# A change to a kernel

A Trainium2 kernel in raw Bass. Each change is traced through the code before it is run; then its result is given, and at the end why.

## The inputs

From the reference program:

~~~python
kernel_name = 'mk_audio_tower_d1_tok_audfeat512_r4_2a58a2'
~~~

The reference program's inputs, by name, type and shape:

~~~text
x: float32 [128, 750, 32]
L0_tok_W: float32 [512, 128]
L0_tok_b: float32 [128]
L0_attn_Wq: float32 [8, 128, 64]
L0_attn_Wk: float32 [8, 128, 64]
L0_attn_Wv: float32 [8, 128, 128]
L0_attn_Wlt: float32 [1024, 128]
L0_ffn_Wr: float32 [128, 8]
L0_ffn_br: float32 [8]
L0_ffn_W1: float32 [8, 128, 512]
L0_ffn_b1: float32 [8, 512]
L0_ffn_W2: float32 [8, 512, 128]
L0_ffn_b2: float32 [8, 128]
~~~

## The kernel

This version passes the check below. Parts that the changes do not touch are left out, as marked.

~~~python
from contextlib import ExitStack
import concourse.bass as bass
from concourse import mybir
ALU = mybir.AluOpType
ACT = mybir.ActivationFunctionType
F32 = mybir.dt.float32
F32R = mybir.dt.float32r
I32 = mybir.dt.int32
AX_X = mybir.AxisListType.X
P = 128
B, L, FEAT = 128, 750, 32
PATCH, STRIDE = 16, 8
S = (L - PATCH) // STRIDE + 1
D = 128
H, E = 8, 64
NE, FF = 8, 512
FC = FF // P
EPS = 1e-5
T = B * S
ROW = STRIDE * FEAT
NROW = S + 1
KC = ROW // P
GB = 4
NG = B // GB
GT = GB * S
HH = H // 2
UN = 2 * GB
WARM = 4
LAG_S, LAG_T, LAG_TK, LAG_M, LAG_V = 1, 2, 3, 4, 8
CT = 512
NCH = T // CT
RT = CT // P
NT = T // P
TURNS = 4
# ... lines 35 to 40 stand in the diff
ROOM = T + TT
TILES = 2 * T // TT + NE - 1
SPARE_ROW = NE * ROOM
SPARE = NE - 1
SORTED_ROWS = SPARE_ROW + SPARE * TT
CEIL = -(-SPARE * TR * ROWW // D)
Y_ROWS = 2 * T + (NE + SPARE) * TT
FIN = 8
FIRST = 4
OUTS = 4
MOST = T // TT
XRING = 6
WRING = 3
W1B = 2 * FF
WB = FC * 2 * D
SETUP = 9
REST = TILES - NE
TABLE_SET = 7
assert 2 * T % TT == 0 and T % CT == 0 and GT <= 512 and HH * S == GT and H * S * D == S * H * D
def at_least(eng, sem, value):
    if isinstance(value, int) and value <= 0:
        return
    eng.wait_ge(sem, value)
# ... lines 64 to 68 left out
def prepared(g, k):
    return UN * (g - 1) + k - 3 if isinstance(g, int) and g < WARM else -1
def exists(g):
    return not isinstance(g, int) or 0 <= g < NG
def build(nc, x, tok_w, tok_b, wq, wk, wv, wlt, wr, br, w1, b1, w2, b2, out):
    ax_dram = nc.dram_tensor("ax_scratch", (T * H * D,), F32, kind="Internal").ap()
    h_dram = nc.dram_tensor("h_scratch", (D, T), F32, kind="Internal").ap()
    sorted_dram = nc.dram_tensor("sorted_scratch", (SORTED_ROWS, ROWW), F32, kind="Internal").ap()
    y_dram = nc.dram_tensor("y_scratch", (Y_ROWS, D), F32, kind="Internal").ap()
    ax_in = ax_dram.rearrange("(b f h i) -> b f h i", f=D, h=H, i=S)
    ax_rows = ax_dram.rearrange("(t c) -> t c", c=H * D)
    x_rows = x.rearrange("b l f -> b (l f)")
    with ExitStack() as ctx, nc.allow_non_contiguous_dma("biases once"):
        def sb(name, shape, dt=F32, stack=ctx):
            return stack.enter_context(nc.sbuf_tensor(name, shape, dt))
        def sem(name):
            return ctx.enter_context(nc.semaphore(name))
        ident = sb("ident", [P, P])
        center = sb("center", [P, P])
        average = sb("average", [P, 1])
        ones = sb("ones", [P, P])
        before = sb("before", [P, P])
        closing = ExitStack()
        outs = sb("outs", [P, OUTS, RT, D], stack=closing)
        closing.close()
        osb = [outs[:, s] for s in range(OUTS)]
        wlt_h = sb("wlt_h", [P, AC, D], F32R)
        wlt_l = sb("wlt_l", [P, AC, D], F32R)
        wlt_f = sb("wlt_f", [P, AC - HL, D])
        w1s = sb("w1s", [D, NE, W1B], F32R)
        loading = ExitStack()
        w2room = sb("w2room", [P, NE, WB], stack=loading)
        loading.close()
        w2s = sb("w2s", [P, NE, WB], F32R)
# ... lines 103 to 109 stand in the diff
        power = sb("power", [P, GB])
        rank = sb("rank", [P, RT, NE])
        hidden = ExitStack()
        hid_h = sb("hid_h", [P, FC, TT], F32R, stack=hidden)
        hid_l = sb("hid_l", [P, FC, TT], F32R, stack=hidden)
        hidden.close()
        arow0 = sb("arow0", [P, RT, H * D])
        raw = arow0[:].rearrange("p r n -> p (r n)")
        hch0 = sb("hch0", [D, CT])
        first = ExitStack()
        tokw = sb("tokw", [P, 2 * KC, D], stack=first)
        tokb = sb("tokb", [D, 1], stack=first)
        pair_h = sb("pair_h", [D, H, D], F32R, stack=first)
        pair_l = sb("pair_l", [D, H, D], F32R, stack=first)
        wv_h = sb("wv_h", [D, H, D], F32R, stack=first)
        wv_l = sb("wv_l", [D, H, D], F32R, stack=first)
        w1last_b = sb("w1last_b", [P, NE // 2 * FF], stack=first)
        xin = sb("xin", [NROW, 2, GB, ROW], stack=first)
# ... lines 128 to 154 left out
        val = sb("val", [D, 2, GB, HH, S], stack=first)
        w1last_a = w2room[:].rearrange("p e n -> p (e n)")[:, 2 * H * GT:2 * H * GT + NE // 2 * FF]
        w1last = (w1last_a, w1last_b[:])
        wv_raw = val[:].rearrange("d a b h i -> d (a b h i)")[:, 0:H * D].rearrange("d (h f) -> d h f", h=H)
        first.close()
        h1tok = sb("h1tok", [P, NT, D])
        padi = sb("padi", [1, NE], I32)
        whosei = sb("whosei", [1, TILES], I32)
        wherei = sb("wherei", [1, TILES], I32)
        ready = sb("ready", [1, 2], I32)
        fillers = sb("fillers", [1, 2])
        real = sb("real", [1, 2], I32)
        second = ExitStack()
        arow = [arow0, sb("arow1", [P, RT, H * D], stack=second)]
        hch = [hch0, sb("hch1", [D, CT], stack=second)]
        aT_h = sb("aT_h", [P, TURNS, CT], F32R, stack=second)
        aT_l = sb("aT_l", [P, TURNS, CT], F32R, stack=second)
        aT_f = sb("aT_f", [P, AC - HL, CT], stack=second)
        h1 = sb("h1", [D, 2, CT], stack=second)
        square = sb("square", [P, RT, D], stack=second)
        sb("behind_tiles", [P, 1072], stack=second)
        lean = sb("lean", [P, RT], stack=second)
        varB = sb("varB", [P, RT], stack=second)
        rstdB = sb("rstdB", [P, 2, RT], stack=second)
        shift = sb("shift", [P, 2, RT], stack=second)
        lg = sb("lg", [P, RT, NE], stack=second)
        eq = sb("eq", [P, RT, NE], stack=second)
        key = sb("key", [P, RT, NE], stack=second)
        one = sb("one", [P, 2, RT, NE], stack=second)
        mask_line = sb("mask_line", [P, 2 * RT, NE], F32R, stack=second)
        mask = mask_line[:, RT - 1:2 * RT - 1]
        upto = sb("upto", [P, RT, NE], F32R, stack=second)
        place = sb("place", [P, RT, NE], stack=second)
        top = sb("top", [P, 8, RT], stack=second)
        base = sb("base", [P, NE], stack=second)
        seat = sb("seat", [P, 2, RT, NE], stack=second)
        posf = sb("posf", [P, 2, RT], stack=second)
        posi = sb("posi", [P, 2, 2, RT], I32, stack=second)
        trow = sb("trow", [P, 2, 2, RT, ROWW], stack=second)
        blank = sb("blank", [P, 2, TR, ROWW], stack=second)
        spare_rows = h1tok[:, NT - CEIL:NT].rearrange("p n d -> p (n d)")[:, 0:SPARE * TR * ROWW].rearrange(
            "p (k r w) -> p k r w", k=SPARE, r=TR)
        ebase = sb("ebase", [P, NE], stack=second)
# ... lines 198 to 204 left out
        jump = sb("jump", [1, NE], stack=second)
        tile_no = sb("tile_no", [1, REST], stack=second)
        past = sb("past", [1, REST, NE], stack=second)
        jumps = sb("jumps", [1, REST, NE], stack=second)
        ahead = sb("ahead", [1, REST], stack=second)
        second.close()
        third = ExitStack()
        tin = sb("tin", [P, XRING, TR, ROWW], stack=third)
        w1t = sb("w1t", [D, 2, W1B], F32R, stack=third)
        w2t = sb("w2t", [P, WRING, WB], F32R, stack=third)
        x_h = sb("x_h", [D, 2, TT], F32R, stack=third)
        x_l = sb("x_l", [D, 2, TT], F32R, stack=third)
        yT = sb("yT", [D, 2, TT], stack=third)
        ytok = sb("ytok", [P, 2, TR, D], stack=third)
        third.close()
        fourth = ExitStack()
        yroom = sb("yroom", [P, FIN - FIRST, 2, RT, D], stack=fourth)
        sb("tile_room", [P, 8240], stack=fourth)
# ... lines 223 to 234 stand in the diff
        ws_2 = [sem(f"ws_2_{e}") for e in range(NE)]
        cs = sem("cs")
        qkT_done, qkT_kept, pair_done, pair_kept = (sem(n) for n in ("qkT_done", "qkT_kept", "pair_done", "pair_kept"))
        split_v, split_lt, high_kept, low_kept, split_c = (sem(n) for n in (
            "split_v", "split_lt", "high_kept", "low_kept", "split_c"))
        ws_b1, ws_last, w1_based, ws_b2 = (sem(n) for n in ("ws_b1", "ws_last", "w1_based", "ws_b2"))
        x_in = [sem("x_in0"), sem("x_in1")]
        xT_done, xT_kept, h_done, h_kept, h_out = (sem(n) for n in ("xT_done", "xT_kept", "h_done", "h_kept", "h_out"))
        htok_done, sixes_kept, moments_kept, var_kept, xcent_kept, rstd_kept, xtok_kept = (sem(n) for n in (
            "htok_done", "sixes_kept", "moments_kept", "var_kept", "xcent_kept", "rstd_kept", "xtok_kept"))
        xnT_kept, xnh_kept, xnl_kept, xn_done, xtokh_kept, xtokl_kept = (sem(n) for n in (
            "xnT_kept", "xnh_kept", "xnl_kept", "xn_done", "xtokh_kept", "xtokl_kept"))
        z_done, z_kept = sem("z_done"), sem("z_kept")
        score_done, peak_kept, cent_kept, exp_kept, total_kept, inv_kept = (sem(n) for n in (
            "score_done", "peak_kept", "cent_kept", "exp_kept", "total_kept", "inv_kept"))
        prob_kept, probT_done, probTh_kept, probTl_kept = (sem(n) for n in (
            "prob_kept", "probT_done", "probTh_kept", "probTl_kept"))
        mix_done, mixh_kept, mixl_kept, val_done, val_kept = (sem(n) for n in (
            "mix_done", "mixh_kept", "mixl_kept", "val_done", "val_kept"))
        val_out = [sem("val_out0"), sem("val_out1")]
        a_in = [sem("a_in0"), sem("a_in1")]
        aT_done, aTh_kept, aTl_kept, proj_done, h1_kept = (sem(n) for n in (
# ... lines 257 to 264 stand in the diff
        passed, padi_kept, table_set, ready_kept, blanks_in = (sem(n) for n in (
            "passed", "padi_kept", "table_set", "ready_kept", "blanks_in"))
        pads_set = sem("pads_set")
        table, pads_in, spares_in = (sem(n) for n in ("table", "pads_in", "spares_in"))
        tile_in = [sem(f"tile_in{i}") for i in range(XRING)]
        w1_in = [sem("w1_in0"), sem("w1_in1")]
        w2_in = [sem(f"w2_in{i}") for i in range(WRING)]
        xt_done, xh_kept, xl_kept = (sem(n) for n in ("xt_done", "xh_kept", "xl_kept"))
        hid_done, hidh_kept, hidl_kept, part_done = (sem(n) for n in ("hid_done", "hidh_kept", "hidl_kept", "part_done"))
        yT_kept, yt_done, ytok_kept = (sem(n) for n in ("yT_kept", "yt_done", "ytok_kept"))
        y_out = [sem("y_out0"), sem("y_out1")]
        y_in = [sem(f"y_in{i}") for i in range(FIN)]
        sum1_kept, sum2_kept, real_kept = sem("sum1_kept"), sem("sum2_kept"), sem("real_kept")
        out_sent = [sem(f"out_sent{i}") for i in range(OUTS)]
        Z_FIRST = {6: 9, 7: 11}
        Z_MID = {2: 5, 3: 7, 5: 8}
        Z_THEN = {1: 4, 2: 6, 6: 10}
        NR = 20
        block = ctx.enter_context(nc.Block())
        mm = nc.tensor.matmul
        def three(dst, wh, wl, vh, vl, start, stop):
            mm(dst, wh, vh, start=start, stop=False)
            mm(dst, wh, vl, start=False, stop=False)
            return mm(dst, wl, vh, start=False, stop=stop)
# ... lines 289 to 345 left out
                eng.wait_ge(val_out[half], 16 * NG)
        @block.sync
        def _(sp):
            def load_x(g, i, q):
                at_least(sp, xT_done, KC * (g - 1))
                if isinstance(g, int):
                    src = x_rows[g * GB:(g + 1) * GB, 0:NROW * ROW]
                else:
                    src = x_rows[bass.ds(g * GB, GB), 0:NROW * ROW]
                sp.dma_start(xin[:, q], src.rearrange("b (r c) -> r b c", c=ROW)).then_inc(x_in[q], 16)
            def store_h(g):
                at_least(sp, h_kept, g + 1)
                dst = h_dram[:, g * GT:(g + 1) * GT] if isinstance(g, int) else h_dram[:, bass.ds(g * GT, GT)]
                sp.dma_start(dst, hT[:]).then_inc(h_out, 16)
            def load_a(c, i, q):
                at_least(sp, aT_done, AC * (c - 1))
                at_least(sp, h1_kept, c - 1)
                if isinstance(c, int):
# ... lines 364 to 370 stand in the diff
            sp.wait_ge(x_in[0], 16)
            load_x(1, 0, 1)
            sp.dma_start(wv_raw, wv.rearrange("h d f -> d h f")).then_inc(ws_v, 16)
            store_h(0)
            def step(g, k, i, q):
                nxt = g + 1
                if k == 0 and exists(g + 2):
                    load_x(g + 2, i + 1, q)
                if k == 3 and exists(nxt):
                    store_h(nxt)
                if isinstance(g, int) and g == WARM - 1 and k == 5:
                    sp.wait_ge(pads_set, 2)
                    for e in range(NE):
                        sp.dma_start(sorted_dram[e * ROOM:e * ROOM + TT, :].rearrange("(p r) w -> p r w", p=P),
                                     pad_rows[:]).then_inc(blanks_in, 16)
                if isinstance(g, int) and g == NG - 1 and k == 0:
                    sp.wait_ge(low_kept, NE)
                    for half in (0, 1):
# ... lines 389 to 391 left out
                if h % HH == HH - 1 and exists(gv):
                    half = h // HH
                    at_least(sp, val_kept, H * gv + h + 1)
                    dst = ax_in[gv * GB:(gv + 1) * GB] if isinstance(gv, int) else ax_in[bass.ds(gv * GB, GB)]
                    sp.dma_start(dst[:, :, half * HH:(half + 1) * HH, :].rearrange("b f h i -> f b (h i)"),
# ... lines 397 to 424 left out
            def load_tile(n, i, q):
                if isinstance(n, int) and n < NE:
                    rows = sorted_dram[n * ROOM:n * ROOM + TT, :]
                else:
                    row = sp.value_load(wherei[0:1, bass.ds(n, 1)], min_val=0, max_val=SORTED_ROWS - TT)
                    rows = sorted_dram[bass.ds(row, TT), :]
                at_least(sp, y_out[q % 2], 16 * TR * (XRING // 2 * (i - 1) + q // 2 + 1))
                sp.dma_start(tin[:, q], rows.rearrange("(p r) w -> p r w", p=P)).then_inc(tile_in[q], 16)
            sp.wait_ge(proj_done, AC * NCH)
            sp.wait_ge(h1_kept, NCH - 1)
# ... lines 435 to 470 left out
            def rows(ap, c, first):
                sl = slice(first + c * CT, first + (c + 1) * CT) if isinstance(c, int) else bass.ds(c * CT + first, CT)
                return ap[sl, :].rearrange("(p r) d -> p r d", p=P)
            def load_y(c, i, q):
# ... lines 475 to 478 left out
                for choice in (0, 1):
                    sp.dma_start(yin[q][:, choice], rows(y_dram, c, (1 - choice) * T)).then_inc(y_in[q], 16)
# ... lines 481 to 483 left out
        def _(pool):
# ... lines 485 to 489 left out
            const(pool.memset(ident[:], 0.0))
# ... lines 491 to 494 left out
            const(pool.memset(before[:], 1.0))
            pool.wait_ge(cs, count[0])
            const(pool.affine_select(out=ident[:], in_=ident[:], compare_op=ALU.not_equal, fill=1.0, base=0,
# ... lines 498 to 500 left out
            const(pool.affine_select(out=before[:], in_=before[:], compare_op=ALU.is_gt, fill=0.0, base=0,
# ... lines 502 to 508 left out
            def scale_prob(g, k):
# ... lines 510 to 513 left out
                nc.gpsimd.tensor_tensor(prob[:, k % 2], expo[:, k % 2],
                                        inv[:, k % 2].unsqueeze(2).to_broadcast([S, HH, S]), ALU.mult).then_inc(prob_kept, 1)
# ... lines 516 to 519 left out
            def scale_xtok(g):
# ... lines 521 to 524 left out
                nc.gpsimd.tensor_tensor(xtok[:], xcent[:], rstdA[:].unsqueeze(2).to_broadcast([S, GB, D]),
                                        ALU.mult).then_inc(xtok_kept, 1)
# ... lines 527 to 591 left out
            for half in (0, 1):
                lay(pool.iota(trow[:, half, :, :, D:D + 1].bitcast(I32), pattern=[[-T, 2], [1, RT]],
                              base=T + (half - 2) * CT, channel_multiplier=RT))
            lay(pool.memset(trow[:, :, :, :, D - 1:D], 1.0))
# ... lines 596 to 618 left out
            def root2(c, q):
                pool_waits((var2_kept, c + 1), (trow_kept, 2 * c - 2), (mask_kept, c - 1))
                nc.gpsimd.tensor_tensor(rstdB[:, q], varB[:], power[:], ALU.pow).then_inc(rstd2_kept, 1)
            def scatter(c, q, first, last):
                if isinstance(c, int) and c == 0 and first == 0:
                    pool_waits((blanks_in, 16 * NE))
                if first == 0:
                    pool_waits((trow_kept, 2 * c + 2), (posi_kept, c + 1))
                for choice, r in [(k // RT, k % RT) for k in range(first, last)]:
                    pool.indirect_dma_start(
                        out=sorted_dram, out_offset=bass.IndirectOffsetOnAxis(ap=posi[:, q, choice, r:r + 1], axis=0),
                        in_=trow[:, q, choice, r], in_offset=None).then_inc(scattered[q], 16)
# ... lines 631 to 654 left out
            def add_second(c, i, q):
                at_least(pool, sum1_kept, c + 1)
                nc.gpsimd.tensor_tensor(osb[q % OUTS], osb[q % OUTS], yin[q][:, 1], ALU.add).then_inc(sum2_kept, 1)
            blocks(pool, NCH, FIN, add_second)
        @block.scalar
        def _(act):
            A = nc.scalar.activation
# ... lines 662 to 665 left out
            def keep_xT(g, c, room=front_ps[1]):
                at_least(act, xT_done, KC * g + c + 1)
                at_least(act, h_done, g)
                A(xT[:, c], room[:, 0:GB * NROW].rearrange("p (b r) -> p b r", b=GB), ACT.Copy).then_inc(xT_kept, 1)
            def keep_h(g):
# ... lines 671 to 673 left out
                A(hT[:], front_ps[0][:, 0:GT], ACT.Identity, bias=tokb[:]).then_inc(h_kept, 1)
            def keep_xnh(g, q):
# ... lines 676 to 678 left out
                A(xn_h[:], front_ps[0][:, 0:GT], ACT.Copy).then_inc(xnh_kept, 1)
            def keep_xnT(g, q):
                at_least(act, xn_done, g + 1)
                at_least(act, score_done, UN * (g - 1))
                A(xnT[:, q], front_ps[0][:, 0:GT], ACT.Copy).then_inc(xnT_kept, 1)
            def keep_z(g, h, room=front_ps[1]):
                at_least(act, z_done, H * g + h + 1)
                at_least(act, score_done, UN * (g - 1) + (h // HH + 1) * GB)
                A(z[:, :, h, :], room[:, 0:GT].rearrange("d (b j) -> d b j", b=GB), ACT.Copy).then_inc(z_kept, 1)
# ... lines 688 to 690 left out
            A(total[:, 0], ones[0:S, 0:HH], ACT.Copy)
# ... lines 692 to 704 left out
            def step(g, k, i, q):
                gt, kt = back(g, k, LAG_TK)
                if exists(gt):
# ... lines 708 to 710 left out
                    A(probT_h[:, kt % 2], probT_ps[kt % 2][0:S, 0:GT].rearrange("j (h i) -> j h i", h=HH),
                      ACT.Copy).then_inc(probTh_kept, 1)
# ... lines 713 to 717 left out
                if exists(gm):
# ... lines 719 to 722 left out
                    A(mix_h[:, half * HH:(half + 1) * HH, b, :],
                      mix_ps[:, 0:GT].rearrange("d (h i) -> d h i", h=HH), ACT.Copy).then_inc(mixh_kept, 1)
                keep_zs(g, k, Z_MID)
                if exists(g):
# ... lines 727 to 729 left out
                    A(expo[:, k % 2], cent[:, k % 2], ACT.Exp, scale=1.0 / E).then_inc(exp_kept, 1)
                gv, h = back(g, k, LAG_V)
                if exists(gv):
# ... lines 733 to 737 left out
                    A(val[:, half, :, h % HH, :], val_ps[:, 0:GT].rearrange("f (b i) -> f b i", b=GB),
                      ACT.Copy).then_inc(val_kept, 1)
                keep_zs(g, k, Z_THEN)
                if k == 0 and exists(g + 1):
                    keep_h(g + 1)
                if k in (3, 4) and exists(g + 2):
                    keep_xT(g + 2, k - 3)
                j = prepared(g, k)
                if j >= 1 and j % 2 == 1 and (j - 1) // 2 < NE:
                    e = (j - 1) // 2
                    act.wait_ge(w1_based, e + 1)
                    A(w1s[:, e, 0:FF], raw[:, e * FF:(e + 1) * FF], ACT.Copy).then_inc(high_kept, 1)
            steps_first(act, step)
            first_part_computed(act)
            def keep_aTh(c, j):
                m = AC * c + j
                at_least(act, aT_done, m + 1)
                at_least(act, proj_done, m - TURNS + 1)
                dst = aT_h[:, j % TURNS] if j < HL else aT_f[:, j - HL]
                A(dst, turn_ps[j % TURNS][:], ACT.Copy).then_inc(aTh_kept, 1)
            def keep_squares(c, q, half):
# ... lines 759 to 765 stand in the diff
                at_least(act, shift_kept, c + 1)
# ... lines 767 to 773 stand in the diff
                at_least(act, res_done, c + 1)
# ... lines 775 to 781 stand in the diff
            for j in range(AC):
                keep_aTh(0, j)
            def chunk(c, i, q, more):
                for j in range(AC):
                    if more:
                        keep_aTh(c + 1, j)
                    if j == 1:
                        keep_res(c, q)
                    if j in (2, 3):
                        keep_squares(c, q, j - 2)
                    if j == AC - 1:
                        keep_trow(c, q, 0)
                        keep_trow(c, q, 1)
                        keep_gapexp(c)
                    if isinstance(c, int) and 1 <= c <= NE and j == 0:
                        act.wait_ge(ws_2[c - 1], 16)
                        A(w2split[:, c - 1, :, 0], w2raw[:, c - 1, :, 1], ACT.Copy).then_inc(high_kept, 1)
            steps_second(act, chunk)
            def keep_x(n, q):
                at_least(act, xt_done, n + 1)
                at_least(act, hid_done, FC * (n - 1))
                A(x_h[:, q % 2], xt_ps[:], ACT.Copy).then_inc(xh_kept, 1)
            def keep_hid(n, f):
                at_least(act, hid_done, FC * n + f + 1)
                at_least(act, part_done, FC * (n - 1) + f + 1)
                A(hid_h[:, f], hid_ps[f][:], ACT.Relu).then_inc(hidh_kept, 1)
            def keep_yT(m, b, e):
                at_least(act, part_done, FC * (m + 1))
                at_least(act, yt_done, m - 1)
                bias = b2T[:, e:e + 1] if isinstance(e, int) else b2T[:, bass.ds(e, 1)]
                A(yT[:, b % 2], y_ps[b % 2][:], ACT.Identity, bias=bias).then_inc(yT_kept, 1)
# ... lines 813 to 842 left out
        def _(dve):
            V = nc.vector
            dve.wait_ge(cs, 9)
            for j in range(4):
                dve.wait_ge(qkT_done, j + 1)
                V.tensor_copy(raw[0:E, 2048 + 512 * j:2048 + 512 * (j + 1)], bank[2 + j][0:E, :]).then_inc(qkT_kept, 1)
            def split_pair(j):
                dve.wait_ge(pair_done, j + 1)
                src = bank[6 + j][:].rearrange("p (h d) -> p h d", h=4)
# ... lines 852 to 864 left out
            def keep_var(g):
                dve.wait_ge(moments_kept, g + 1)
                at_least(dve, rstd_kept, g)
                V.tensor_scalar(varA[:].unsqueeze(2), moments[:, :, 1:2], EPS, None, ALU.add).then_inc(var_kept, 1)
            def keep_xcent(g):
                dve.wait_ge(moments_kept, g + 1)
                at_least(dve, xtok_kept, g)
                V.tensor_tensor(xcent[:], front_ps[0][0:S, :].rearrange("t (b d) -> t b d", b=GB),
                                moments[:, :, 0:1].to_broadcast([S, GB, D]), ALU.subtract).then_inc(xcent_kept, 1)
# ... lines 874 to 885 left out
            def split_rest(k):
                if k == 0:
                    dve.wait_ge(ws_small, 3 * 16)
                    V.tensor_copy(ones_r[:], ones[:]).then_inc(split_c, 1)
                    V.tensor_copy(before_r[:], before[:]).then_inc(split_c, 1)
# ... lines 891 to 904 left out
            def step(g, k, i, q):
                gs, ks = back(g, k, LAG_S)
                if exists(gs):
                    n = UN * gs + ks
                    at_least(dve, exp_kept, n + 1)
                    V.tensor_reduce(total[:, ks % 2], expo[:, ks % 2], AX_X, ALU.add).then_inc(total_kept, 1)
# ... lines 911 to 924 left out
                if exists(g):
# ... lines 926 to 928 left out
                    V.tensor_tensor(cent[:, k % 2], sc, peak[:, k % 2].unsqueeze(2).to_broadcast([S, HH, S]),
# ... lines 930 to 948 left out
                    keep_sixes(g + 1)
                if k == 2 and exists(g + 1):
                    keep_xcent(g + 1)
                if k == 4 and exists(g + 1):
                    keep_xnl(g + 1)
                if isinstance(g, int) and g == 0:
                    split_rest(k)
            steps_first(dve, step)
            first_part_computed(dve)
            def keep_aTl(c, j):
                at_least(dve, aTh_kept, AC * c + j + 1)
                at_least(dve, proj_done, AC * c + j - TURNS + 1)
                V.tensor_tensor(aT_l[:, j % TURNS], turn_ps[j % TURNS][:], aT_h[:, j % TURNS].bitcast(F32),
                                ALU.subtract).then_inc(aTl_kept, 1)
            def keep_h1(c, i, q):
                at_least(dve, proj_done, AC * (c + 1))
                if isinstance(c, int):
                    dve.wait_ge(a_in[q], 32 * (c // 2 + 1))
# ... lines 967 to 978 stand in the diff
                V.tensor_scalar(varB[:], varB[:], EPS, None, ALU.add).then_inc(var2_kept, 1)
            step_no = [0]
            wide = lambda a: a.unsqueeze(2).to_broadcast([P, RT, NE])
            def link(c, ins):
                step_no[0] += 1
                ins.then_inc(route, 1)
                dve.wait_ge(route, NR * c + step_no[0])
            def take_logits(c, q):
                step_no[0] = 0
# ... lines 988 to 994 stand in the diff
                link(c, V.tensor_reduce(m, lg[:], AX_X, ALU.max))
                link(c, V.tensor_tensor(eq[:], lg[:], wide(m), ALU.is_equal))
            def first_of_equals(c, which):
                kk = top[:, 4 + which]
                link(c, V.tensor_tensor(key[:], eq[:], rank[:], ALU.mult))
                link(c, V.tensor_reduce(kk, key[:], AX_X, ALU.max))
                link(c, V.tensor_tensor(one[:, 1 - which], rank[:], wide(kk), ALU.is_equal))
            def without_first(c):
                link(c, V.scalar_tensor_tensor(lg[:], one[:, 1], -3.0e38, lg[:], ALU.mult, ALU.add))
            def chosen(c):
                at_least(dve, count_done, c)
                step_no[0] += 1
                V.tensor_tensor(mask, one[:, 0], one[:, 1], ALU.add).then_inc(route, 1)
                V.tensor_tensor(top[:, 2], top[:, 1], top[:, 0], ALU.subtract).then_inc(gap_kept, 1)
                dve.wait_ge(route, NR * c + step_no[0])
                line = mask_line[:].bitcast(F32)
                windows = bass.AP(tensor=line.tensor, offset=line.offset,
                                  ap=[list(line.ap[0]), [NE, RT], [1, NE], [NE, RT]])
                with nc.allow_low_precision("whole numbers up to 4"):
                    V.tensor_reduce(upto[:], windows, AX_X, ALU.add).then_inc(mask_kept, 1)
            def weigh(c, q):
                at_least(dve, gapexp_kept, c + 1)
                at_least(dve, scattered[q], 16 * 2 * RT * (c // 2) if isinstance(c, int) else 8 * 2 * RT * (c - q))
                dve.wait_ge(goal_kept, SETUP)
                gate = [trow[:, q, choice, :, D + 1:D + 2] for choice in (0, 1)]
                ratio = top[:, 3].unsqueeze(2)
                mine = trow[:, q, :, :, D:D + 1].bitcast(I32)
                link(c, V.tensor_scalar(top[:, 6], top[:, 3], 1.0, None, ALU.add))
                link(c, V.reciprocal(gate[1], top[:, 6].unsqueeze(2)))
                V.tensor_scalar(mine, mine, 2 * CT, None, ALU.add)
                V.tensor_tensor(gate[0], gate[1], ratio, ALU.mult)
            def rows_of(c, q):
                at_least(dve, count_done, c + 1)
                link(c, V.tensor_tensor(place[:], count_ps[:, 64:64 + RT * NE].rearrange("p (r e) -> p r e", r=RT),
                                        base[:].unsqueeze(1).to_broadcast([P, RT, NE]), ALU.add))
                link(c, V.tensor_tensor(base[:], count_ps[:, 64 + RT * NE:64 + (RT + 1) * NE], base[:], ALU.add))
                link(c, V.tensor_tensor(seat[:], one[:], place[:].unsqueeze(1).to_broadcast([P, 2, RT, NE]), ALU.mult))
                link(c, V.tensor_reduce(posf[:], seat[:], AX_X, ALU.add))
                V.tensor_copy(posi[:, q], posf[:]).then_inc(posi_kept, 1)
# ... lines 1034 to 1045 stand in the diff
                    lined[0] += 1
                    ins.then_inc(ready_kept, 1)
                    dve.wait_ge(ready_kept, lined[0])
                nxt(V.tensor_tensor(held[:], base[0:1], ebase[0:1], ALU.subtract))
                nxt(V.tensor_reduce(least[:, 0:1], held[:], AX_X, ALU.min))
                nxt(V.tensor_scalar(least[:, 1:2], least[:, 0:1], float(TT), -16.0 * 2 * RT, ALU.is_ge, ALU.mult))
                for half in (0, 1):
                    V.tensor_scalar(ready[:, half:half + 1], least[:, 1:2], 16.0 * 2 * RT * ((NCH + 1 - half) // 2), None,
                                    ALU.add).then_inc(ready_kept, 1)
            CHOSEN = 14
            def chunk(c, i, q, more):
                after_first = not isinstance(c, int) or c > 0
                keep_h1(c, i, q)
                for j in range(AC):
                    if j == 4:
                        keep_var2(c)
                    if more and j < HL:
                        keep_aTl(c + 1, j)
# ... lines 1064 to 1092 left out
            def then(ins):
                done[0] += 1
                ins.then_inc(route, 1)
                dve.wait_ge(route, NR * NCH + done[0])
            V.tensor_copy(padi[:], base[0:1, :]).then_inc(padi_kept, 1)
            def count_tiles():
                dve.wait_ge(table_set, TABLE_SET)
                then(V.tensor_tensor(held[:], base[0:1], ebase[0:1], ALU.subtract))
                then(V.tensor_tensor(holds[:], held[:].unsqueeze(2).to_broadcast([1, NE, MOST - 1]),
                                     starts[:].unsqueeze(1).to_broadcast([1, NE, MOST - 1]), ALU.is_gt))
                then(V.tensor_reduce(more_line[:, NE:2 * NE], holds[:], AX_X, ALU.add))
                line = more_line[:]
                windows = bass.AP(tensor=line.tensor, offset=line.offset + 1, ap=[list(line.ap[0]), [1, NE], [1, NE]])
                then(V.tensor_reduce(cum[:], windows, AX_X, ALU.add))
                then(V.scalar_tensor_tensor(jump[:], more_line[:, NE:2 * NE], -float(TT), rooms[:], ALU.mult, ALU.add))
            def list_tiles():
                then(V.tensor_tensor(past[:], tile_no[:].unsqueeze(2).to_broadcast([1, REST, NE]),
                                     cum[:].unsqueeze(1).to_broadcast([1, REST, NE]), ALU.is_ge))
                then(V.tensor_reduce(ahead[:], past[:], AX_X, ALU.add))
                then(V.tensor_scalar(whosei[:, NE:TILES], ahead[:], float(NE - 1), None, ALU.min))
                then(V.tensor_tensor(jumps[:], past[:], jump[:].unsqueeze(1).to_broadcast([1, REST, NE]), ALU.mult))
                then(V.tensor_reduce(ahead[:], jumps[:], AX_X, ALU.add))
                then(V.scalar_tensor_tensor(ahead[:], tile_no[:], float(TT), ahead[:], ALU.mult, ALU.add))
                V.tensor_scalar(wherei[:, NE:TILES], ahead[:], float(TT), None, ALU.add).then_inc(table, 1)
            def count_fillers():
                for half in (0, 1):
                    then(V.tensor_reduce(fillers[:, half:half + 1], past[:, half:REST:2, NE - 1], AX_X, ALU.add))
                for half in (0, 1):
                    V.tensor_scalar(real[:, half:half + 1], fillers[:, half:half + 1], -16.0 * TR,
                                    16.0 * TR * ((TILES + 1 - half) // 2), ALU.mult, ALU.add).then_inc(real_kept, 1)
# ... lines 1123 to 1129 left out
            def weigh_y(m, b):
# ... lines 1131 to 1135 left out
                V.tensor_tensor(ytok[:, b % 2], yt_ps[:].rearrange("p (r d) -> p r d", r=TR),
                                tin[:, b, :, D + 1:D + 2].to_broadcast([P, TR, D]), ALU.mult).then_inc(ytok_kept, 1)
# ... lines 1138 to 1155 left out
            def add_first(c, i, q):
# ... lines 1157 to 1159 left out
                V.tensor_tensor(osb[q % OUTS], yin[q][:, 0], res, ALU.add).then_inc(sum1_kept, 1)
            dve.wait_ge(res_kept, NCH)
            blocks(dve, NCH, FIN, add_first)
        @block.tensor
        def _(pe):
            pe.wait_ge(cs, 9)
            def turn_x(g, c, i, q, room=front_ps[1], opening=False):
# ... lines 1167 to 1172 left out
                for b in range(GB):
                    ins = nc.tensor.transpose(room[:, b * NROW:(b + 1) * NROW],
                                              xin[:, q, b, c * P:(c + 1) * P], ident[0:NROW, 0:NROW])
                ins.then_inc(xT_done, 1)
            def embed(g, piece):
# ... lines 1178 to 1182 left out
                ins = mm(front_ps[0][:, 0:GT], tokw[:, late * KC + c], xT[:, c, :, late:late + S],
# ... lines 1184 to 1186 left out
            def turn_first(g):
                at_least(pe, h_kept, g + 1)
                for b in range(GB):
                    ins = nc.tensor.transpose(front_ps[0][0:S, b * D:(b + 1) * D], hT[:, b * S:(b + 1) * S], ident[:])
                ins.then_inc(htok_done, 1)
            def turn_xn(g):
                at_least(pe, xtok_kept, g + 1)
                for b in range(GB):
                    ins = nc.tensor.transpose(front_ps[0][:, b * S:(b + 1) * S], xtok[:, b], ident[0:S, 0:S])
# ... lines 1196 to 1215 left out
            for j in range(4):
                for m in range(4):
                    o = (4 * j + m) * E
                    ins = nc.tensor.transpose(bank[2 + j][0:E, m * D:(m + 1) * D], raw[:, o:o + E], ident[:])
# ... lines 1220 to 1222 left out
            for j in range(2):
                for m in range(4):
# ... lines 1225 to 1227 left out
                    ins = mm(bank[6 + j][:, m * D:(m + 1) * D], qT, kT, start=True, stop=True)
# ... lines 1229 to 1238 left out
            def step(g, k, i, q):
                if exists(g):
# ... lines 1241 to 1244 left out
                    mm(score_ps[k % 2][0:S, 0:GT], xnT[:, q, b * S:(b + 1) * S], z[:, b, half * HH:(half + 1) * HH, :],
# ... lines 1246 to 1264 left out
                if exists(gt):
# ... lines 1266 to 1268 left out
                    for m in range(HH):
                        ins = nc.tensor.transpose(probT_ps[kt % 2][0:S, m * S:(m + 1) * S], prob[:, kt % 2, m], ident[0:S, 0:S])
# ... lines 1271 to 1291 left out
            def turn_a(c, j, q):
                m = AC * c + j
                if j == 0:
                    if isinstance(c, int):
                        pe.wait_ge(a_in[q], 32 * (c // 2 + 1))
                    else:
                        pe.wait_ge(a_in[q], 16 * (c - q + 2))
# ... lines 1299 to 1301 left out
                    at_least(pe, aTl_kept, HL * (c - 1) + j + TURNS + 1)
                else:
                    at_least(pe, aTh_kept, m - TURNS + 1)
                for r in range(RT):
                    ins = nc.tensor.transpose(turn_ps[j % TURNS][:, r * P:(r + 1) * P], arow[q][:, r, j * P:(j + 1) * P], ident[:])
                ins.then_inc(aT_done, 1)
            def project(c, j):
                m = AC * c + j
                if j == 0:
                    at_least(pe, h1_kept, c)
                at_least(pe, aTh_kept, m + 1)
                if j >= HL:
                    mm(proj_ps[:], wlt_f[:, j - HL], aT_f[:, j - HL], start=False, stop=j == AC - 1).then_inc(proj_done, 1)
                    return
                at_least(pe, aTl_kept, HL * c + j + 1)
                three(proj_ps[:], wlt_h[:, j], wlt_l[:, j], aT_h[:, j % TURNS], aT_l[:, j % TURNS],
                      j == 0, False).then_inc(proj_done, 1)
            def turn_h(c, q):
# ... lines 1320 to 1333 stand in the diff
                   start=True, stop=False)
                ins = mm(count_ps[:, 64 + NE:64 + (RT + 1) * NE], ones_r[:], upto[:].rearrange("p r e -> p (r e)"),
                         start=False, stop=True)
                ins.then_inc(count_done, 1)
            mm(count_ps[:, 0:NE], center[:], wrs[:], start=True, stop=True).then_inc(wrc_done, 1)
            for j in range(AC + LAG_P):
                if j < AC:
                    turn_a(0, j, 0)
                if j >= LAG_P:
                    project(0, j - LAG_P)
            def chunk(c, i, q, more):
                for j in range(AC + LAG_P):
                    if more and j < AC:
                        turn_a(c + 1, j, 1 - q)
                    if j == 0 and (not isinstance(c, int) or c > 0):
# ... lines 1349 to 1358 stand in the diff
            pe.wait_ge(trow_kept, 2 * NCH)
            pe.wait_ge(res_kept, NCH)
            def turn_tile(n, i, q):
                at_least(pe, tile_in[q % XRING], 16 * (i + q // XRING + 1))
                at_least(pe, xl_kept, n)
                for r in range(TR):
                    ins = nc.tensor.transpose(xt_ps[:, r * P:(r + 1) * P], tin[:, q % XRING, r, 0:D], ident[:])
                ins.then_inc(xt_done, 1)
            def first_layer(n, i, q, f):
                b = q % 2
                if f == 0:
                    at_least(pe, xl_kept, n + 1)
                    at_least(pe, w1_in[b], 16 * (XRING // 2 * i + q // 2 + 1))
                at_least(pe, hidl_kept, FC * (n - 1) + f + 1)
                high, low = (w1t[:, b, half * FF + f * P:half * FF + (f + 1) * P] for half in (0, 1))
                three(hid_ps[f][:], high, low, x_h[:, b], x_l[:, b], True, True).then_inc(hid_done, 1)
            def second_layer(n, i, q, f):
                b = q % 2
# ... lines 1377 to 1382 left out
            def turn_y(m, b):
                at_least(pe, yT_kept, m + 1)
                at_least(pe, ytok_kept, m)
                for r in range(TR):
                    ins = nc.tensor.transpose(yt_ps[:, r * D:(r + 1) * D], yT[:, b, r * P:(r + 1) * P], ident[:])
# ... lines 1388 to 1427 left out
~~~

## The check

Each version is built for the chip and then run in the instruction-level simulator with its race detector on. The run must end, and the outputs must be finite and agree with the reference within bounds. A version can fail by a data race, a semaphore race, a deadlock, NaN or inf, wrong values, a read of memory that it has not written, or a refusal by the build. The simulator fills memory that was never written with NaN and refuses most reads of bytes that still belong to an earlier tile.

## Change 1, to the kernel above

~~~diff
--- before.py
+++ after.py
@@ -35,6 +35,7 @@
 LAG_P = 2
 HL = 6
 AC = H * D // P
+LW = D + NE + 1
 ROWW = D + 2
 TT = 512
 TR = TT // P
@@ -103,7 +104,8 @@
         w2raw, w2split = (t[:].rearrange("p e (c h d) -> p e c h d", c=FC, h=2) for t in (w2room, w2s))
         b2T = sb("b2T", [D, NE])
         wrs = sb("wrs", [D, NE])
-        wrc = sb("wrc", [D, NE + 1])
+        turnw = sb("turnw", [D, LW])
+        wrc = turnw[:, D:LW]
         brs = sb("brs", [P, NE])
         before_r = sb("before_r", [P, P], F32R)
         ones_r = sb("ones_r", [P, P], F32R)
@@ -223,12 +225,15 @@
         yearly = sb("yearly", [P, FIRST, 2, RT, D], stack=fourth)
         yin = [yearly[:, s] if s < FIRST else yroom[:, s - FIRST] for s in range(FIN)]
         fourth.close()
-        bank = [ctx.enter_context(nc.psum_tensor(f"bank{i}", [P, 512], F32)) for i in range(8)]
+        bank = [ctx.enter_context(nc.psum_tensor(f"bank{i}", [P, 512], F32))[:] for i in (0, 1)]
+        pair_ps = ctx.enter_context(nc.psum_tensor("pair_ps", [P, 1024], F32))
+        bank += [pair_ps[:, 0:512], pair_ps[:, 512:1024]]
+        bank += [ctx.enter_context(nc.psum_tensor(f"bank{i}", [P, 512], F32))[:] for i in (4, 5, 6, 7)]
         front_ps, score_ps, probT_ps, mix_ps, val_ps = bank[0:2], bank[2:4], bank[4:6], bank[6], bank[7]
         opening_x, opening_z = ((front_ps[1], bank[2]), (bank[4], bank[5])), (front_ps[1], bank[2], bank[3], bank[4])
-        turn_ps, proj_ps, tok_ps = (bank[0], bank[1], bank[4], bank[7]), bank[2], bank[3]
-        count_ps, logit_ps = bank[5], bank[6]
-        lg_ps = logit_ps[:, 0:RT * (NE + 1)].rearrange("p (r e) -> p r e", r=RT)
+        turn_ps, proj_ps, count_ps = (bank[0], bank[1], bank[4], bank[7]), bank[6], bank[5]
+        hl_ps = pair_ps[:].rearrange("p (a n) -> p a n", a=2)[:, :, 0:2 * LW].rearrange("p a (b w) -> p a b w", b=2)
+        tok_ps = [hl_ps[:, r // 2, r % 2, 0:D] for r in range(RT)]
         xt_ps, hid_ps, y_ps, yt_ps = bank[0], bank[1:5], bank[5:7], bank[7]
         ws_small, ws_tok, ws_qk, ws_v, ws_lt, ws_1 = (sem(n) for n in (
             "ws_small", "ws_tok", "ws_qk", "ws_v", "ws_lt", "ws_1"))
@@ -257,8 +262,8 @@
             "aT_done", "aTh_kept", "aTl_kept", "proj_done", "h1_kept"))
         wrc_done, wrc_kept, lean_kept, square_kept, var2_kept, rstd2_kept, shift_kept = (sem(n) for n in (
             "wrc_done", "wrc_kept", "lean_kept", "square_kept", "var2_kept", "rstd2_kept", "shift_kept"))
-        lg_done, route, mask_kept, gap_kept, gapexp_kept, count_done, posi_kept = (sem(n) for n in (
-            "lg_done", "route", "mask_kept", "gap_kept", "gapexp_kept", "count_done", "posi_kept"))
+        route, mask_kept, gap_kept, gapexp_kept, count_done, posi_kept = (sem(n) for n in (
+            "route", "mask_kept", "gap_kept", "gapexp_kept", "count_done", "posi_kept"))
         trow_kept, res_done, res_kept, goal_kept = (sem(n) for n in (
             "trow_kept", "res_done", "res_kept", "goal_kept"))
         scattered = [sem("scattered0"), sem("scattered1")]
@@ -364,7 +369,7 @@
                     rows, cols = ax_rows[c * CT:(c + 1) * CT, :], h_dram[:, c * CT:(c + 1) * CT]
                 else:
                     rows, cols = ax_rows[bass.ds(c * CT, CT), :], h_dram[:, bass.ds(c * CT, CT)]
-                sp.dma_start(arow[q][:], rows.rearrange("(p r) n -> p r n", p=P)).then_inc(a_in[q], 16)
+                sp.dma_start(arow[q][:], rows.rearrange("(r p) n -> p r n", p=P)).then_inc(a_in[q], 16)
                 sp.dma_start(hch[q][:], cols).then_inc(a_in[q], 16)
             load_x(0, 0, 0)
             sp.dma_start(tokw[:], tok_w.rearrange("(c p) d -> p c d", p=P)).then_inc(ws_tok, 16)
@@ -759,7 +764,7 @@
                 at_least(act, lean_kept, c + 1)
                 at_least(act, rstd2_kept, c)
                 for r in range(RT // 2 * half, RT // 2 * (half + 1)):
-                    ins = A(square[:, r], tok_ps[:, r * D:(r + 1) * D], ACT.Square, scale=D ** -0.5, bias=lean[:, r:r + 1],
+                    ins = A(square[:, r], tok_ps[r], ACT.Square, scale=D ** -0.5, bias=lean[:, r:r + 1],
                             accum_out=varB[:, r:r + 1])
                 ins.then_inc(square_kept, 1)
             def keep_trow(c, q, half):
@@ -767,7 +772,7 @@
                 at_least(act, scattered[q], 16 * 2 * RT * (c // 2) if isinstance(c, int) else 8 * 2 * RT * (c - q))
                 act.wait_ge(goal_kept, SETUP)
                 for r in range(RT // 2 * half, RT // 2 * (half + 1)):
-                    ins = A(trow[:, q, :, r, 0:D - 1], tok_ps[:, r * D:(r + 1) * D - 1].unsqueeze(1).to_broadcast([P, 2, D - 1]),
+                    ins = A(trow[:, q, :, r, 0:D - 1], tok_ps[r][:, 0:D - 1].unsqueeze(1).to_broadcast([P, 2, D - 1]),
                             ACT.Identity, scale=rstdB[:, q, r:r + 1], bias=shift[:, q, r:r + 1])
                 ins.then_inc(trow_kept, 1)
             def keep_res(c, q):
@@ -775,7 +780,7 @@
                 if isinstance(c, int) and c == NE:
                     act.wait_ge(spares_in, 16 * SPARE)
                 dst = h1tok[:, c * RT:(c + 1) * RT] if isinstance(c, int) else h1tok[:, bass.ds(c * RT, RT)]
-                A(dst, tok_ps[:].rearrange("p (r d) -> p r d", r=RT), ACT.Copy).then_inc(res_kept, 1)
+                A(dst.rearrange("p (a b) d -> p a b d", a=2), hl_ps[:, :, :, 0:D], ACT.Copy).then_inc(res_kept, 1)
             def keep_gapexp(c):
                 at_least(act, gap_kept, c + 1)
                 A(top[:, 3], top[:, 2], ACT.Exp).then_inc(gapexp_kept, 1)
@@ -967,12 +972,12 @@
                 else:
                     dve.wait_ge(a_in[q], 16 * (c - q + 2))
                 at_least(dve, res_done, c - 1)
-                V.tensor_tensor(h1[:, q].rearrange("d (r p) -> d r p", r=RT), proj_ps[:].rearrange("d (r p) -> d r p", r=RT),
-                                hch[q][:].rearrange("d (p r) -> d r p", r=RT), ALU.add).then_inc(h1_kept, 1)
+                V.tensor_tensor(h1[:, q], proj_ps[:], hch[q][:], ALU.add).then_inc(h1_kept, 1)
+            two = lambda a: a.rearrange("p (a b) -> p a b", a=2)
             def keep_lean(c):
-                at_least(dve, lg_done, c + 1)
+                at_least(dve, res_done, c + 1)
                 at_least(dve, square_kept, 2 * c)
-                V.tensor_copy(lean[:].unsqueeze(2), lg_ps[:, :, NE:NE + 1]).then_inc(lean_kept, 1)
+                V.tensor_copy(two(lean[:]).unsqueeze(3), hl_ps[:, :, :, LW - 1:LW]).then_inc(lean_kept, 1)
             def keep_var2(c):
                 at_least(dve, square_kept, 2 * c + 2)
                 at_least(dve, rstd2_kept, c)
@@ -988,7 +993,8 @@
                 at_least(dve, trow_kept, 2 * c - 2)
                 at_least(dve, rstd2_kept, c + 1)
                 V.scalar_tensor_tensor(shift[:, q], lean[:], D ** 0.5, rstdB[:, q], ALU.mult, ALU.mult).then_inc(shift_kept, 1)
-                link(c, V.tensor_tensor(lg[:], lg_ps[:, :, 0:NE], wide(rstdB[:, q]), ALU.mult))
+                link(c, V.tensor_tensor(lg[:].rearrange("p (a b) e -> p a b e", a=2), hl_ps[:, :, :, D:D + NE],
+                                        two(rstdB[:, q]).unsqueeze(3).to_broadcast([P, 2, 2, NE]), ALU.mult))
                 link(c, V.tensor_tensor(lg[:], lg[:], brs[:].unsqueeze(1).to_broadcast([P, RT, NE]), ALU.add))
             def largest(c, which):
                 m = top[:, which]
@@ -1034,12 +1040,13 @@
             dve.wait_ge(wrc_done, 1)
             V.memset(wrc[:, NE:NE + 1], -(D ** -1.5)).then_inc(wrc_kept, 1)
             V.tensor_copy(wrc[:, 0:NE], count_ps[:, 0:NE]).then_inc(wrc_kept, 1)
+            V.tensor_copy(turnw[:, 0:D], ident[:]).then_inc(wrc_kept, 1)
             for j in range(HL):
                 keep_aTl(0, j)
             first_part_over(dve)
             V.tensor_scalar(mask_line[:], ident[:, 0:2 * RT * NE].rearrange("p (r e) -> p r e", e=NE), 0.0, None,
                             ALU.mult).then_inc(wrc_kept, 1)
-            dve.wait_ge(wrc_kept, 3)
+            dve.wait_ge(wrc_kept, 4)
             def first_tiles_ready():
                 lined = [0]
                 def nxt(ins):
@@ -1320,14 +1327,11 @@
                 at_least(pe, h1_kept, c + 1)
                 at_least(pe, trow_kept, 2 * c)
                 at_least(pe, res_kept, c)
+                at_least(pe, mask_kept, c)
+                tokens = h1[:, q].rearrange("d (p r) -> d r p", r=RT)
                 for r in range(RT):
-                    ins = nc.tensor.transpose(tok_ps[:, r * D:(r + 1) * D], h1[:, q, r * P:(r + 1) * P], ident[:])
+                    ins = mm(hl_ps[:, r // 2, r % 2], tokens[:, r], turnw[:], start=True, stop=True)
                 ins.then_inc(res_done, 1)
-            def logits(c, q):
-                at_least(pe, mask_kept, c)
-                for r in range(RT):
-                    ins = mm(lg_ps[:, r], h1[:, q, r * P:(r + 1) * P], wrc[:], start=True, stop=True)
-                ins.then_inc(lg_done, 1)
             def count(c):
                 at_least(pe, mask_kept, c + 1)
                 mm(count_ps[:, 64:64 + (RT + 1) * NE], before_r[:], mask_line[:, RT - 1:2 * RT].rearrange("p r e -> p (r e)"),
@@ -1349,10 +1353,9 @@
                         count(c - 1)
                     if j == 1:
                         turn_h(c, q)
-                        logits(c, q)
                     if more and j >= LAG_P:
                         project(c + 1, j - LAG_P)
-            pe.wait_ge(wrc_kept, 3)
+            pe.wait_ge(wrc_kept, 4)
             steps_second(pe, chunk)
             count(NCH - 1)
             pe.wait_ge(posi_kept, NCH)
~~~

### Trace

1. Hunks in order.
 - `LW = D + NE + 1` = 137.
 - `turnw` [128, 137] replaces `wrc` [128, 9]; `wrc` becomes a view of columns 128 to 136. This adds 512 bytes per partition.
 - PSUM: `pair_ps` [P, 1024] is allocated third and gives `bank[2]`, `bank[3]`; all banks become access patterns. `proj_ps` moves from bank 2 to bank 6. `tok_ps` (bank 3) and `logit_ps` (bank 6) become `hl_ps` over banks 2 and 3.
 - `lg_done` is gone.
 - `load_a`: `(p r)` becomes `(r p)`.
 - ACT: squares, `keep_trow` and `keep_res` read `hl_ps`.
 - DVE: `keep_h1` loses its rearranges; `keep_lean` waits on `res_done`; logits are read through 4-D views; identity is copied into `turnw`; the `wrc_kept` target becomes 4.
 - PE: four matmuls replace four transposes plus four logit matmuls; `wrc_kept` 4.

2. Geometry. Do two outputs fit one bank? `hl_ps` has steps 512, 137, 1. Outputs r = 0, 1 take columns 0 to 136 and 137 to 273 of bank 2; r = 2, 3 take the same columns of bank 3. The last byte used is 274 * 4 = 1096 of 2048, so no matmul crosses a bank. PSUM totals 2 + 2 + 4 = 8 banks. Slices such as `bank[2 + j][0:E, :]`, `hid_ps[f][:]` and `turn_ps[j % TURNS][:]` are plain slices of access patterns.

3. Does the second matmul in a bank, with `start=True`, spoil the first? The Trainium skill's PSUM page says the first-matmul flag clears written bits over the bank, not data, and each matmul here is a complete group. Nothing later accumulates there, so r = 0 keeps its values.

4. Token order. Is the permutation the same as before? `arow[p, r]` now holds row 128r + p of the chunk. `turn_a` puts it in column 128r + p, so the projection column equals the token number. `hch` columns are token numbers also, so the plain add is right: column 5 gets token 5 from both. Then `tokens[:, r]` takes columns 4p + r: for r = 1, p = 1 that is token 5, and the output row is p = 1. Old form: `arow[1, 1]` was row 5, in column 128 + 1, transposed to row 1 of block r = 1. They are identical, and agree with `channel_multiplier=RT` and `pattern=[[-T, 2], [1, RT]]` in `trow`.

5. Values of the new product. `out = lhsT.T @ rhs`, lhsT [128, 128], rhs [128, 137]. Columns 0 to 127 give h1 transposed through the identity, 128 to 135 the centered logits, 136 the lean column -(D**-1.5) times the sum. `h1` and `turnw` are both F32, as the old logit matmul's operands were. Adding products with zero leaves finite values unchanged.

6. Who writes `turnw`? `V.memset(wrc[:, NE:NE + 1], ...)`, `V.tensor_copy(wrc[:, 0:NE], ...)` and `V.tensor_copy(turnw[:, 0:D], ident[:])` cover columns 136, 128 to 135 and 0 to 127. Increments: 1, 2, 3, then `mask_line` makes 4. PE has `pe.wait_ge(wrc_kept, 4)` before `steps_second`, where the first `turn_h` is. All four increments come from DVE, and 4 needs all of them. DVE waited on `cs` 9 before reading `ident`.

7. Writes to `hl_ps` against old readers. For c = 1, PE waits `h1_kept` 2, `trow_kept` 2, `res_kept` 1, `mask_kept` 1. `trow_kept` 2 covers both halves of chunk 0; these needed `shift_kept`, which follows `rstd2_kept`, `var2_kept` and the squares. The lean copy precedes the squares through `lean_kept`. The logits read is closed by `link` before the mask, so `mask_kept` 1 covers it. `res_kept` covers the copy. The same formula holds at c = 11 and c = 22 (NCH = 23).

8. Does the earlier `mask_kept` wait make a cycle? At j = 0, `count(c - 1)` already waits `mask_kept` c before `turn_h(c)` at j = 1. At c = 0 the value is 0 and no wait is issued. The mask of chunk c - 1 needs nothing from `turn_h(c)`. No cycle.

9. Removed `logits` and `lg_done`. `keep_lean` now waits `res_done` c + 1, incremented by the last of the four matmuls; matmuls complete in program order by the tensor engine page. `take_logits` follows on DVE after the lean chain. The `h1` slot: `keep_h1(c)` waits `res_done` c - 1, so the matmuls of chunk c - 2, the only readers left, are done.

10. `proj_ps` in bank 6. Chunk 0's first project overwrites the former mix bank. The mix readers are `mixh_kept` on ACT and its low counterpart on DVE; the PE wait lines are left out, but the value product consumes both splits, so PE's own stream must have passed them. Later, `project(c + 1, 0)` waits `h1_kept` c + 1, so DVE's read of bank 6 precedes it. In the last part bank 6 is `y_ps[1]`; its last reader, `keep_h1(22)`, precedes `turn_h(22)` on PE.

11. Banks 2 and 3 at the boundaries. Before: the score readers feed probabilities that PE has consumed. After: PE waits `trow_kept` 46, `res_kept` 23, `posi_kept` 23, after every `hl_ps` read.

12. ACT and DVE reading the same bank. `keep_res(c)` waits `res_done` c + 1, and so does `keep_lean(c)`. The first reads columns 0 to 127 and 137 to 264 of both banks, the second columns 136 and 273. Nothing orders them. Likewise `keep_trow` can run beside the logits read, both after `shift_kept`. Before the change these were banks 3 and 6. The PSUM page counts two engines' reads of one bank and quadrant as a collision on silicon, so this is a real hazard there. Would the check object? All these accesses are reads of disjoint, finished data, so there is no conflicting write. Whether the bank rule is applied to reads is not stated for the simulator. The first part gives a hint: ACT's `keep_xnT` reads `front_ps[0]` waiting only `xn_done` and `score_done`, with no visible wait for DVE's low split of that bank; its call order is left out, so the hint is weak. This stays open as the main risk.

13. Operand legality. `hl_ps[:, :, :, D:D + NE]` is [P, 2, 2, 8], and the broadcast `rstdB` view and `lg` view match: three free dims, and one PSUM input. `keep_res` spans two banks; the Advanced Engine Details page says one instruction may read several banks. The destination `(a b) d` view splits 4 rows into 2 by 2. The strided stationary operand steps 4 elements within the partition, which dim 0 allows.

14. Space. The 512 extra bytes move all later overlays equally; the total cannot be formed here.

15. Weighing. Values, counts, slots and write-after-read orders close. The riskiest new access is `keep_res` beside `keep_lean` in banks 2 and 3: read against read, after `res_done`. No write is unordered with it, since `turn_h` waits `res_kept`, `trow_kept` and `mask_kept`. The forecast is a pass, with a bank conflict as the alternative.

Verdict before the run: it passes the check (chance of passing: 72 in 100).

### Result

The version failed with a data race.

~~~text
PsumBankConflict: PSUM bank conflict (core 0): Activation READ(pair_ps) and the earlier DVE READ(pair_ps) both use PSUM bank 2, partitions 0-31, and nothing orders them: the earlier instruction is DVE instruction #1917 and engine Activation is only synchronized with DVE instructions through #1914.
Prior Instruction I-6035 : DVE TensorCopy wait:S[res_done]>=1 out=[dt.float32@lean_set:[[4, 128], [1, 4]]] in=[dt.float32@pair_ps_set+136:[[1024, 128], [512, 2], [137, 2]]]  update:S[lean_kept]++1
Current Instruction I-3576 : ACT Activation wait:S[res_done]>=1 out=[dt.float32@h1tok_set:[[11776, 128], [1, 512]]] in=[dt.float32@pair_ps_set:[[1024, 128], [512, 2], [137, 2], [1, 128]], 0, 1, 0] func=ActivationFunctionType.Copy  update:S[res_kept]++1
~~~

## Trying a fix

Step 12 names it: `keep_lean` (DVE #1917) and `keep_res` (ACT) read `pair_ps`, bank 2, both after only `res_done` 1. `keep_trow` beside the logits read is the same slip. ACT must follow each DVE read; reordering existing instructions supplies that without new waits or counts.

~~~diff
--- before.py
+++ after.py
@@ -791,8 +791,8 @@
                     if more:
                         keep_aTh(c + 1, j)
-                    if j == 1:
-                        keep_res(c, q)
                     if j in (2, 3):
                         keep_squares(c, q, j - 2)
+                    if j == 2:
+                        keep_res(c, q)
                     if j == AC - 1:
                         keep_trow(c, q, 0)
@@ -993,7 +993,7 @@
                 at_least(dve, trow_kept, 2 * c - 2)
                 at_least(dve, rstd2_kept, c + 1)
-                V.scalar_tensor_tensor(shift[:, q], lean[:], D ** 0.5, rstdB[:, q], ALU.mult, ALU.mult).then_inc(shift_kept, 1)
                 link(c, V.tensor_tensor(lg[:].rearrange("p (a b) e -> p a b e", a=2), hl_ps[:, :, :, D:D + NE],
                                         two(rstdB[:, q]).unsqueeze(3).to_broadcast([P, 2, 2, NE]), ALU.mult))
+                V.scalar_tensor_tensor(shift[:, q], lean[:], D ** 0.5, rstdB[:, q], ALU.mult, ALU.mult).then_inc(shift_kept, 1)
                 link(c, V.tensor_tensor(lg[:], lg[:], brs[:].unsqueeze(1).to_broadcast([P, RT, NE]), ALU.add))
             def largest(c, which):
~~~

`keep_res` now follows the first squares, whose `lean_kept` wait orders it after the lean read, and precedes the second squares, so `rstd2_kept` orders the logits read after it. `shift_kept` now follows the logits read, which orders `keep_trow`. No count or space changes, and neither move adds a wait that could close a cycle. The remaining risk is a hidden fault at bank 6's handover or in the left-out lines; a pass is likely. Chance of passing: 86 in 100.

The patched version passed the check.

The passing run confirms the two reorderings together; neither was tested alone, and nothing was run on a chip. The patch cures the fault. It gives up `keep_res` beside `keep_lean` and `keep_trow` beside the logits read. "ACT must follow each DVE read" is false: `keep_res` and the squares precede the logits read, which `rstd2_kept` orders after them. An order either way is enough.

## Why change 1 failed

By the PSUM page, two engines must not access one bank and quadrant unordered, reads included. Before the change, the lean and logits reads used bank 6 and ACT's token reads bank 3.

A chip would be harmed if the reads overlap in time (not run): the page measured ScalarE-read with VectorE-read at disjoint columns raising `PSUM_COLLISION`, and says that colliding readers mostly get wrong data.

The trace in hindsight. Step 12 found the exact pair, `keep_res` beside `keep_lean`, and wrote "Nothing orders them". It kept the pair as the main risk but discounted it because "there is no conflicting write", and step 15 ranked it below a pass as "read against read". That leaned on a bank conflict needing a write, although step 12 itself cited the page that counts reads against reads. The identical waits, `at_least(act, res_done, c + 1)` and `at_least(dve, res_done, c + 1)`, were printed, and so was ACT's call of `keep_res` at j == 1, before the squares that wait `lean_kept`; together they decide it.

The hint drawn from `keep_xnT` was no evidence, since the waits of DVE's low split there are not printed. The second pair named in step 12, `keep_trow` beside the logits read, is also unordered in the failing text, though no run reports it. In the patched version `shift_kept` is raised only after `link` has waited for that read, so `keep_trow` follows it. The columns of step 2, the semaphore values of steps 6 and 7 and the chunk count of step 7 hold.

To carry over. When a change packs results formerly in separate PSUM banks into one bank, list every TensorE, ScalarE and VectorE access to that bank. For each pair on different engines that shares a quadrant, find an order in either direction, through one semaphore or a chain of them, even when both only read disjoint columns.
